# DLRM tower: gathered embeddings, pairwise bilinear interactions, three-layer perceptron

A Trainium2 kernel in raw Bass, and a series of changes to it. Each change is traced through the code, then its result is given.

The batch of 2048 is processed in eight chunks of 256. For each chunk the Pool gathers 32 fields of embedding rows into `rows`, ScalarE and VectorE split them into high and low halves, and TensorE transposes them for 72 bilinear events per chunk. In the first chunk the kernel matrix is also built in `split_k`, in 31 pieces of 1024 columns: the sync queue loads two `staging` slots, ScalarE copies the high half, and VectorE or the Pool subtracts to make the low half. VectorE multiplies each event's PSUM tile by a leaf into `prod`, `select` sums the products into `zacc`, and the perceptron of a chunk runs during the next one, the last chunk's at the end. Every engine has its own program, and counting semaphores alone order them.

## The inputs

The reference program's inputs, by name, type and shape:

~~~text
dense_ctx: float32 [2048, 16]
ids: int32 [2048, 32]
tbl_0: float32 [1000, 64]
tbl_1: float32 [1000, 64]
tbl_2: float32 [12500, 64]
tbl_3: float32 [125000, 64]
tbl_4: float32 [1250, 64]
tbl_5: float32 [125000, 64]
tbl_6: float32 [125000, 64]
tbl_7: float32 [12500, 64]
tbl_8: float32 [1000, 64]
tbl_9: float32 [1250, 64]
tbl_10: float32 [12500, 64]
tbl_11: float32 [12500, 64]
tbl_12: float32 [1250, 64]
tbl_13: float32 [12500, 64]
tbl_14: float32 [1000, 64]
tbl_15: float32 [12500, 64]
tbl_16: float32 [1250, 64]
tbl_17: float32 [1250, 64]
tbl_18: float32 [1000, 64]
tbl_19: float32 [1000, 64]
tbl_20: float32 [1250, 64]
tbl_21: float32 [12500, 64]
tbl_22: float32 [1000, 64]
tbl_23: float32 [1000, 64]
tbl_24: float32 [1250, 64]
tbl_25: float32 [1250, 64]
tbl_26: float32 [12500, 64]
tbl_27: float32 [1000, 64]
tbl_28: float32 [1000, 64]
tbl_29: float32 [1250, 64]
tbl_30: float32 [1000, 64]
tbl_31: float32 [1000, 64]
W_top1: float32 [512, 512]
b_top1: float32 [512]
W_top2: float32 [512, 256]
b_top2: float32 [256]
W_top3: float32 [256, 1]
L0_rec_kernel: float32 [64, 496, 64]
~~~

## The kernel

This version passes the check below.

~~~python
import numpy as np
import concourse.bass as bass
from concourse import mybir
from contextlib import ExitStack
F32 = mybir.dt.float32
F32R = mybir.dt.float32r
U32 = mybir.dt.uint32
ALU = mybir.AluOpType
ACT = mybir.ActivationFunctionType
B = 2048
F = 32
D = 64
H = D // 2
N1, N2 = 512, 256
CTX = 16
NB = 256
NCH = B // NB
BT = NB // 128
GF = 4
NG = F // GF
NP = F // 2
KCOLS = F * (F - 1) // 2 * D
KPIECE = 1024
NPIECE = KCOLS // KPIECE
POOL_PIECES = range(14, 19)
NZ = 4
XR, PR, UR, ER, SR, WR = 3, 6, 4, 4, 2, 2
LAG = 5
FOLD_EVERY = 2
SELW = 64
LEAVES = (4, 3, 2, 1)
FC = 512
def owner_columns():
    at, col = {}, 0
    for i in range(F):
        for g in [i // GF] + list(range(i // GF)):
            n = min(GF, i - GF * g)
            at[i, g] = (col, n)
            col += 2 * n * H
    return at
class Event:
    def __init__(self, kind, pair, leaf):
        self.kind, self.pair, self.leaf = kind, pair, leaf
        self.owners = {"cross": [(0, 0, 4), (1, 1, 4)], "inner": [(0, 0, 2), (1, 1, 3)],
                       "single": [(0, 1, 1)]}[kind]
def event_plan():
    events = []
    for g in range(NG):
        a, b = 2 * g, 2 * g + 1
        cross = [[Event("cross", m, leaf) for leaf in range(g)] for m in (a, b)]
        inner, single = Event("inner", b, g), Event("single", a, g)
        if g == NG - 1:
            events += cross[0] + [single] + cross[1] + [inner]
        elif g == 5:
            events += cross[0] + [inner, single] + cross[1]
        else:
            events += cross[0] + cross[1] + [inner, single]
    d, inner_slot = 0, {}
    for ev in events:
        if ev.kind != "single":
            ev.slot = d
            d += 1
            if ev.kind == "inner":
                inner_slot[ev.leaf] = ev.slot
    for ev in events:
        if ev.kind == "single":
            ev.slot = inner_slot[ev.leaf]
    assert d == NZ * 16
    return events, inner_slot
EVENTS, INNER_SLOT = event_plan()
NE = len(EVENTS)
NBATCH = NE // 2
SLOTS = NZ * 16
def z_place(slot, owner, k):
    return slot // 16, 32 * (2 * (slot % 2) + owner) + 4 * (slot // 2 % 8) + k
Z_LAST = [max(n // 2 for n, ev in enumerate(EVENTS) if ev.slot // 16 == z) for z in range(NZ)]
assert all(EVENTS[2 * b + 2].slot // 16 == z + 1 for z, b in enumerate(Z_LAST[:-1]))
PREFETCH = [("U", 0, 58), ("U", 1, 60), ("U", 2, 65), ("Q", 0, 66), ("Q", 1, 68)]
PREPS = [("U", 3, 0), ("U", 4, 2), ("U", 5, 3), ("Q", 2, 4)]
for _g in range(3, NG):
    PREPS += [("U", 2 * _g, _g * (_g - 1)), ("U", 2 * _g + 1, _g * (_g - 1) + 2), ("Q", _g, _g * (_g - 1) + 4)]
NPREP = len(PREFETCH) + len(PREPS)
ORDER = {(k, n): i for i, (k, n, _) in enumerate(PREFETCH + PREPS)}
SPLITS = {m: e - 2 for k, m, e in PREPS if k == "U" and m > 3}
SPLITS_NEXT = {0: 56, 1: 58, 2: 63, 3: 70}
MLP_AT = [7, 9, 11, 13, 15, 17, 19]
TAIL_WEIGHTS_AT = 50
WEIGHTS_AT = [1, 3, 8, 10, 12, 14]
M1, M2 = N1 // 128, N2 // 128
NMLP = M1 + M2 + 1
FOLDED = [b for b in range(NBATCH - LAG // 2) if b % FOLD_EVERY == FOLD_EVERY - 1
          and all(ev.kind == "cross" for ev in EVENTS[2 * b:2 * b + 2])]
NFOLD = len(FOLDED)
LAST_EVENT = {m: max(n for n, ev in enumerate(EVENTS) if ev.pair == m) for m in range(NP)}
LAST_LEAF = {g: max(n for n, ev in enumerate(EVENTS) if ev.leaf == g) for g in range(NG)}
FIRST_EVENT = {m: min(n for n, ev in enumerate(EVENTS) if ev.pair == m) for m in range(NP)}
FIRST_LEAF = {g: min(n for n, ev in enumerate(EVENTS) if ev.leaf == g) for g in range(NG)}
KAT = owner_columns()
def pieces_needed(e):
    end = max(KAT[2 * ev.pair + f, ev.leaf][0] + KAT[2 * ev.pair + f, ev.leaf][1] * H + 128
              for ev in EVENTS[:e + 1] for _, f, _ in ev.owners)
    return min(NPIECE, -(-end // KPIECE))
def pieces_at(e):
    before = 0 if e < 0 else pieces_needed(min(e + 3, NE - 1))
    upto = pieces_needed(min(e + 4, NE - 1)) if e < NE - 1 else NPIECE
    return range(before, upto)
def pool_pieces(n):
    return sum(p < n for p in POOL_PIECES)
def count(chunk, per_chunk, k):
    return chunk * per_chunk + k
def positive(chunk, per_chunk, k):
    return not isinstance(chunk, int) or count(chunk, per_chunk, k) > 0
def dlrm_tower(nc, dense_t, ids, tables, w1, b1, w2, b2, w3, kmat, ident_in, sel_in, out):
    ids_v = ids.rearrange("(c t p) f -> c p t f", t=BT, p=128)
    dense_v = dense_t.rearrange("f (c b) -> c f b", b=NB)
    out_v = out.rearrange("(c b) o -> c o b", b=NB)
    ctx = ExitStack()
    with ctx:
        def sb(name, shape, dt=F32):
            return ctx.enter_context(nc.sbuf_tensor(name, shape, dt))
        def sem(name):
            return ctx.enter_context(nc.semaphore(name))
        split_k = sb("split_k", [128, KCOLS], F32R)
        leaf_q = sb("leaf_q", [128, NG, 2 * NB])
        emb_hl = sb("emb_hl", [128, UR, 2, NB], F32R)
        emb_lh = sb("emb_lh", [128, UR, 2, NB], F32R)
        rows_hl = sb("rows_hl", [128, 2, BT, 2, 2 * D])
        rows = sb("rows", [128, ER, BT, GF, D])
        prod = sb("prod", [128, PR, 2, 2, NB])
        zs = sb("zs", [128, NZ, NB])
        spare = sb("spare", [128, SR * KPIECE])
        weights = spare[:, 0:WR * NZ * 128].rearrange("p (r k n) -> p r k n", r=WR, k=NZ)
        h1 = spare[:, WR * NZ * 128:].rearrange("p (m b) -> p m b", m=M1)
        sel = sb("sel", [128, len(LEAVES), SELW])
        ident = sb("ident", [128, 128])
        ids_sb = sb("ids_sb", [128, BT, F], U32)
        b1_sb = sb("b1_sb", [128, M1])
        b2_sb = sb("b2_sb", [128, M2])
        w3_sb = sb("w3_sb", [128, M2])
        h2 = zs[:, 0:M2, :]
        y_row = h1[0:1, 0, :]
        tiles = [ctx.enter_context(nc.psum_tensor(f"tile{i}", [128, 2 * FC], F32)) for i in range(XR)]
        zacc = ctx.enter_context(nc.psum_tensor("zacc", [128, FC], F32))
        misc = ctx.enter_context(nc.psum_tensor("misc", [128, FC], F32))
        consts_in = sem("consts_in")
        weights_in = [sem(f"weights_in{i}") for i in range(WR)]
        ids_in = sem("ids_in")
        slot_free = sem("slot_free")
        block_free = sem("block_free")
        row_ready = sem("row_ready")
        gathered = [sem(f"gathered{i}") for i in range(ER)]
        staged = [sem(f"staged{i}") for i in range(SR)]
        k_high = sem("k_high")
        k_low = sem("k_low")
        k_low_pool = sem("k_low_pool")
        high_made = sem("high_made")
        low_made = sem("low_made")
        prep_filled = sem("prep_filled")
        prep_kept = sem("prep_kept")
        swapped = [sem(f"swapped{i}") for i in range(UR)]
        tile_done = sem("tile_done")
        mult_done = sem("mult_done")
        folded = sem("folded")
        selected = sem("selected")
        z_kept = sem("z_kept")
        dense_in = sem("dense_in")
        tail_weights_in = sem("tail_weights_in")
        mlp_filled = sem("mlp_filled")
        mlp_kept = sem("mlp_kept")
        out_stored = sem("out_stored")
        block = ctx.enter_context(nc.Block())
        def staging(p):
            return spare[:, (p % SR) * KPIECE:(p % SR + 1) * KPIECE]
        def tail_bank(step):
            return [tiles[0][:, 0:FC], tiles[0][:, FC:], tiles[1][:, 0:FC], tiles[1][:, FC:],
                    misc[:, :], zacc[:, :], tiles[2][:, 0:FC]][step]
        def tail_weights(step):
            place = rows[:, step].rearrange("p t f d -> p (t f d)") if step < ER \
                else rows_hl[:, step - ER].rearrange("p t f d -> p (t f d)")
            return place.rearrange("p (k n) -> p k n", k=NZ)
        @block.gpsimd
        def _(pool):
            def load_ids(c):
                pool.dma_start(ids_sb[:], ids_v[c]).then_inc(ids_in, 16)
                pool.wait_ge(ids_in, count(c, 16, 16))
            def gather(c, g):
                prev, pg = (c, g - ER) if g >= ER else (c - 1, g - ER + NG)
                if positive(prev, NP, 2 * pg + 2):
                    pool.wait_ge(low_made, count(prev, NP, 2 * pg + 2))
                if positive(prev, NPREP, ORDER["Q", pg] + 1):
                    pool.wait_ge(prep_filled, count(prev, NPREP, ORDER["Q", pg] + 1))
                pool.sem_inc(slot_free, 1)
                for f in range(GF):
                    for t in range(BT):
                        field = GF * g + f
                        pool.indirect_dma_start(
                            rows[:, g % ER, t, f, :], None, tables[field],
                            bass.IndirectOffsetOnAxis(ap=ids_sb[:, t, field:field + 1], axis=0),
                        ).then_inc(gathered[g % ER], 16)
            def k_low_part(p):
                pool.wait_ge(k_high, p + 1)
                part = split_k[D:2 * D, p * KPIECE:(p + 1) * KPIECE]
                nc.gpsimd.tensor_tensor(part, staging(p)[D:2 * D], part.bitcast(F32),
                                        ALU.subtract).then_inc(k_low_pool, 1)
            def chunk(c, first, last):
                for g in range(2, NG):
                    gather(c, g)
                if first:
                    for g in range(NG - ER, NG):
                        pool.wait_ge(gathered[g % ER], 2 * GF * BT * 16)
                    for p in POOL_PIECES:
                        k_low_part(p)
                    pool.wait_ge(k_low_pool, len(POOL_PIECES))
                if not last:
                    for g in range(NG - ER, NG):
                        pool.wait_ge(gathered[g % ER], count(c, 2 * GF * BT * 16, 2 * GF * BT * 16))
                    load_ids(c + 1)
                    gather(c + 1, 0)
                    gather(c + 1, 1)
            load_ids(0)
            gather(0, 0)
            gather(0, 1)
            chunk(0, True, False)
            with pool.Fori(1, NCH - 1) as c:
                chunk(c, False, False)
            chunk(NCH - 1, False, True)
        @block.sync
        def _(sp):
            def stage(p):
                before = p - SR
                if before in POOL_PIECES:
                    sp.wait_ge(k_low_pool, pool_pieces(before + 1))
                elif before >= 0:
                    sp.wait_ge(k_low, before + 1 - pool_pieces(before + 1))
                src = kmat[:, p * KPIECE:(p + 1) * KPIECE]
                sp.dma_start(staging(p)[0:D], src).then_inc(staged[p % SR], 16)
                sp.dma_start(staging(p)[D:2 * D], src).then_inc(staged[p % SR], 16)
            def swap(c, m):
                sp.wait_ge(prep_kept, count(c, NPREP, ORDER["U", m] + 1))
                s = m % UR
                sp.dma_start(emb_lh[0:D, s].bitcast(F32), emb_hl[D:2 * D, s].bitcast(F32)).then_inc(swapped[s], 16)
                sp.dma_start(emb_lh[D:2 * D, s].bitcast(F32), emb_hl[0:D, s].bitcast(F32)).then_inc(swapped[s], 16)
            def load_dense(c, z):
                sp.wait_ge(z_kept, count(c, NZ, z + 1))
                sp.sem_inc(block_free, 1)
                for g, slot in INNER_SLOT.items():
                    if slot // 16 == z:
                        row = z_place(slot, 0, 3)[1]
                        sp.dma_start(zs[row:row + 33:32, z, :], dense_v[c, 2 * g:2 * g + 2, :]).then_inc(dense_in, 16)
            def load_weights(c, step):
                if step >= WR:
                    sp.wait_ge(mlp_filled, count(c, NMLP, step - WR + 1))
                src = w1[step] if step < M1 else w2[step - M1]
                sp.dma_start(weights[:, step % WR], src).then_inc(weights_in[step % WR], 16)
            def store(c):
                sp.wait_ge(mlp_kept, count(c, NMLP, NMLP))
                sp.sem_inc(row_ready, 1)
                sp.dma_start(out_v[c], y_row).then_inc(out_stored, 16)
            def chunk(c, first, last):
                for e in range(NE):
                    if first:
                        for p in pieces_at(e):
                            if p + SR < NPIECE:
                                stage(p + SR)
                    for kind, m, at in PREPS:
                        if kind == "U" and at == e:
                            swap(c, m)
                    for kind, m, at in PREFETCH:
                        if kind == "U" and at == e and not last:
                            swap(c + 1, m)
                    for z in range(NZ):
                        if e == 2 * Z_LAST[z] + LAG:
                            load_dense(c, z)
                        if e == 2 * Z_LAST[z] + LAG - NE and not first:
                            load_dense(c - 1, z)
                    if e == TAIL_WEIGHTS_AT and last:
                        sp.wait_ge(prep_filled, count(c, NPREP, NPREP))
                        for step in range(M1 + M2):
                            src = w1[step] if step < M1 else w2[step - M1]
                            sp.dma_start(tail_weights(step), src).then_inc(tail_weights_in, 16)
                    if e in WEIGHTS_AT and not first:
                        load_weights(c - 1, WEIGHTS_AT.index(e))
                    if e == MLP_AT[-1] and not first:
                        store(c - 1)
            for p in range(SR):
                stage(p)
            sp.dma_start(ident[:], ident_in).then_inc(consts_in, 16)
            sp.dma_start(sel[:], sel_in).then_inc(consts_in, 16)
            sp.dma_start(b1_sb[:], b1).then_inc(consts_in, 16)
            sp.dma_start(b2_sb[:], b2).then_inc(consts_in, 16)
            sp.dma_start(w3_sb[:], w3).then_inc(consts_in, 16)
            for p in pieces_at(-1):
                if p + SR < NPIECE:
                    stage(p + SR)
            for m in range(3):
                swap(0, m)
            chunk(0, True, False)
            sp.wait_ge(k_low, NPIECE - len(POOL_PIECES))
            with sp.Fori(1, NCH - 1) as c:
                chunk(c, False, False)
            chunk(NCH - 1, False, True)
            load_dense(NCH - 1, NZ - 1)
            store(NCH - 1)
            sp.wait_ge(out_stored, 16 * NCH)
        @block.scalar
        def _(act):
            def k_high_part(p):
                act.wait_ge(staged[p % SR], 32 * (p // SR + 1))
                nc.scalar.copy(split_k[:, p * KPIECE:(p + 1) * KPIECE], staging(p)).then_inc(k_high, 1)
            def high_part(c, m):
                g = m // 2
                act.wait_ge(gathered[g % ER], count(c, 2 * GF * BT * 16, (g // ER + 1) * GF * BT * 16))
                prev, pm = (c, m - 2) if m >= 2 else (c - 1, m - 2 + NP)
                if positive(prev, NPREP, ORDER["U", pm] + 1):
                    act.wait_ge(prep_filled, count(prev, NPREP, ORDER["U", pm] + 1))
                f = GF // 2 * (m % 2)
                nc.scalar.copy(rows_hl[:, m % 2, :, :, 0:D].bitcast(F32R),
                               rows[:, g % ER, :, f:f + 2, :]).then_inc(high_made, 1)
            def keep_prep(c, kind, n):
                act.wait_ge(prep_filled, count(c, NPREP, ORDER[kind, n] + 1))
                if kind == "U":
                    prev, pm = (c, n - UR) if n >= UR else (c - 1, n - UR + NP)
                    if positive(prev, NE, LAST_EVENT[pm] + 1):
                        act.wait_ge(tile_done, count(prev, NE, LAST_EVENT[pm] + 1))
                    nc.scalar.copy(emb_hl[:, n % UR].rearrange("p f b -> p (f b)"), misc[:, :]).then_inc(prep_kept, 1)
                else:
                    if positive(c - 1, NE, LAST_LEAF[n] + 1):
                        act.wait_ge(mult_done, count(c - 1, NE, LAST_LEAF[n] + 1))
                    nc.scalar.copy(leaf_q[:, n], misc[:, :]).then_inc(prep_kept, 1)
            def keep_z(c, z):
                act.wait_ge(selected, count(c, NBATCH, Z_LAST[z] + 1))
                if positive(c, NMLP, 0):
                    act.wait_ge(mlp_filled, count(c, NMLP, 0))
                nc.scalar.copy(zs[:, z, :], zacc[:, 0:NB]).then_inc(z_kept, 1)
            def keep_mlp(c, step, bank):
                act.wait_ge(mlp_filled, count(c, NMLP, step + 1))
                if step < M1:
                    if step == 0:
                        if positive(c, 16, 0):
                            act.wait_ge(out_stored, count(c, 16, 0))
                    nc.scalar.activation(h1[:, step, :], bank[:, 0:NB], ACT.Relu,
                                         bias=b1_sb[:, step:step + 1]).then_inc(mlp_kept, 1)
                elif step < M1 + M2:
                    k = step - M1
                    nc.scalar.activation(h2[:, k, :], bank[:, 0:NB], ACT.Relu,
                                         bias=b2_sb[:, k:k + 1]).then_inc(mlp_kept, 1)
                else:
                    nc.scalar.copy(y_row, bank[0:1, 0:NB]).then_inc(mlp_kept, 1)
            def chunk(c, first, last):
                for e in range(NE):
                    for m, at in SPLITS.items():
                        if at == e:
                            high_part(c, m)
                    for m, at in SPLITS_NEXT.items():
                        if at == e and not last:
                            high_part(c + 1, m)
                    if first:
                        for p in pieces_at(e):
                            k_high_part(p)
                    for z in range(NZ):
                        if e == 2 * Z_LAST[z] + LAG:
                            keep_z(c, z)
                        if e == 2 * Z_LAST[z] + LAG - NE and not first:
                            keep_z(c - 1, z)
                    for kind, n, at in PREPS:
                        if at == e:
                            keep_prep(c, kind, n)
                    for kind, n, at in PREFETCH:
                        if at == e and not last:
                            keep_prep(c + 1, kind, n)
                    if e in MLP_AT and not first:
                        keep_mlp(c - 1, MLP_AT.index(e), misc[:, :])
            for p in pieces_at(-1):
                k_high_part(p)
            high_part(0, 0)
            high_part(0, 1)
            keep_prep(0, "U", 0)
            high_part(0, 2)
            keep_prep(0, "U", 1)
            keep_prep(0, "U", 2)
            keep_prep(0, "Q", 0)
            high_part(0, 3)
            keep_prep(0, "Q", 1)
            act.wait_ge(consts_in, 16 * 5)
            chunk(0, True, False)
            with act.Fori(1, NCH - 1) as c:
                chunk(c, False, False)
            chunk(NCH - 1, False, True)
            keep_z(NCH - 1, NZ - 1)
            for step in range(NMLP):
                keep_mlp(NCH - 1, step, tail_bank(step))
        @block.vector
        def _(dve):
            def k_low_part(p):
                dve.wait_ge(k_high, p + 1)
                part = split_k[D:2 * D, p * KPIECE:(p + 1) * KPIECE]
                nc.vector.tensor_tensor(part, staging(p)[D:2 * D], part.bitcast(F32),
                                        ALU.subtract).then_inc(k_low, 1)
            def low_part(c, m):
                dve.wait_ge(high_made, count(c, NP, m + 1))
                f = GF // 2 * (m % 2)
                nc.vector.tensor_tensor(rows_hl[:, m % 2, :, :, D:2 * D], rows[:, m // 2 % ER, :, f:f + 2, :],
                                        rows_hl[:, m % 2, :, :, 0:D], ALU.subtract).then_inc(low_made, 1)
            def multiply(c, e):
                ev = EVENTS[e]
                n = len(ev.owners)
                if e == FIRST_LEAF[ev.leaf]:
                    dve.wait_ge(prep_kept, count(c, NPREP, ORDER["Q", ev.leaf] + 1))
                if positive(c, NBATCH, (e - PR) // 2 + 1):
                    dve.wait_ge(selected, count(c, NBATCH, (e - PR) // 2 + 1))
                dve.wait_ge(tile_done, count(c, NE, e + 1))
                leaf = leaf_q[:, ev.leaf:ev.leaf + 1, :]
                nc.vector.tensor_tensor(
                    prod[:, e % PR, 0:n].rearrange("p o h b -> p o (h b)"),
                    tiles[e % XR][:, 0:n * FC].rearrange("p (o x) -> p o x", o=n),
                    leaf.to_broadcast([128, n, 2 * NB]) if n > 1 else leaf,
                    ALU.mult).then_inc(mult_done, 1)
            def fold(c, b):
                dve.wait_ge(mult_done, count(c, NE, 2 * b + 2))
                s = 2 * b % PR
                nc.vector.tensor_tensor(prod[:, s:s + 2, :, 0], prod[:, s:s + 2, :, 0], prod[:, s:s + 2, :, 1],
                                        ALU.add).then_inc(folded, 1)
            def chunk(c, first, last):
                for e in range(NE):
                    multiply(c, e)
                    if e // 2 in FOLDED and e % 2 and not first:
                        fold(c, e // 2)
                    for m, at in SPLITS.items():
                        if at == e:
                            low_part(c, m)
                    for m, at in SPLITS_NEXT.items():
                        if at == e and not last:
                            low_part(c + 1, m)
                    if first:
                        for p in pieces_at(e):
                            if p not in POOL_PIECES:
                                k_low_part(p)
            for p in pieces_at(-1):
                k_low_part(p)
            for m in range(4):
                low_part(0, m)
            chunk(0, True, False)
            with dve.Fori(1, NCH - 1) as c:
                chunk(c, False, False)
            chunk(NCH - 1, False, True)
        @block.tensor
        def _(pe):
            def bilinear(c, e, first):
                ev = EVENTS[e]
                if e == FIRST_EVENT[ev.pair] or ev.kind == "single":
                    pe.wait_ge(prep_kept, count(c, NPREP, ORDER["U", ev.pair] + 1))
                    if positive(c, 32 * NP // UR, 32 * (ev.pair // UR + 1)):
                        pe.wait_ge(swapped[ev.pair % UR], count(c, 32 * NP // UR, 32 * (ev.pair // UR + 1)))
                if first:
                    n = pool_pieces(pieces_needed(e))
                    pe.wait_ge(k_low, pieces_needed(e) - n)
                    if n:
                        pe.wait_ge(k_low_pool, n)
                if positive(c, NE, e - XR + 1):
                    pe.wait_ge(mult_done, count(c, NE, e - XR + 1))
                for o, f, _ in ev.owners:
                    col, n = KAT[2 * ev.pair + f, ev.leaf]
                    for half in range(2):
                        at = col + half * n * H
                        dst = tiles[e % XR][:, o * FC + half * NB:o * FC + (half + 1) * NB]
                        nc.tensor.matmul(dst, split_k[:, at:at + 128], emb_hl[:, ev.pair % UR, f, :],
                                         start=True, stop=False)
                        last = nc.tensor.matmul(dst, split_k[:, at:at + 128], emb_lh[:, ev.pair % UR, f, :],
                                                start=False, stop=True)
                last.then_inc(tile_done, 1)
            def select(c, b, folds=True):
                pair = [2 * b, 2 * b + 1]
                z = EVENTS[pair[0]].slot // 16
                pe.wait_ge(mult_done, count(c, NE, 2 * b + 2))
                if b == (Z_LAST[z - 1] + 1 if z else 0):
                    if positive(c, NZ, z):
                        pe.wait_ge(z_kept, count(c, NZ, z))
                halves = 2
                if b in FOLDED and folds:
                    halves = 1
                    pe.wait_ge(folded, count(c - 1, NFOLD, FOLDED.index(b) + 1))
                todo = []
                for half in range(halves):
                    for e in pair:
                        ev = EVENTS[e]
                        for o, _, live in ev.owners:
                            todo.append((half, e, o, live))
                for half, e, o, live in todo:
                    ev = EVENTS[e]
                    strip = z_place(ev.slot, o, 0)[1] // 32
                    row = 4 * (ev.slot // 2 % 8) + (2 if ev.kind == "single" else 0)
                    use = [(n, h, oo) for n, x in enumerate(EVENTS) for h in range(1 if n // 2 in FOLDED and folds else 2) for oo, _, _ in x.owners
                           if x.slot // 16 == z and z_place(x.slot, oo, 0)[1] // 32 == strip]
                    key = lambda t: (t[0] // 2, t[1], t[0], t[2])
                    first, final = min(use, key=key), max(use, key=key)
                    last = nc.tensor.matmul(
                        zacc[32 * strip:32 * strip + 32, 0:NB],
                        sel[:, LEAVES.index(live), 32 - row:64 - row], prod[:, e % PR, o, half, :],
                        start=(e, half, o) == first, stop=(e, half, o) == final)
                last.then_inc(selected, 1)
            def prepare(c, kind, n):
                if positive(c, NPREP, ORDER[kind, n]):
                    pe.wait_ge(prep_kept, count(c, NPREP, ORDER[kind, n]))
                if kind == "U":
                    pe.wait_ge(low_made, count(c, NP, n + 1))
                    for f in range(2):
                        for t in range(BT):
                            at = f * NB + t * 128
                            last = nc.tensor.transpose(misc[:, at:at + 128], rows_hl[:, n % 2, t, f, :], ident[:])
                else:
                    pe.wait_ge(gathered[n % ER], count(c, 2 * GF * BT * 16, (n // ER + 1) * GF * BT * 16))
                    for half in range(2):
                        for t in range(BT):
                            at = half * NB + t * 128
                            last = nc.tensor.transpose(misc[:, at:at + 128],
                                                       rows[:, n % ER, t].rearrange("p f d -> p (f d)")[:, half::2],
                                                       ident[:])
                last.then_inc(prep_filled, 1)
            def perceptron(c, step):
                if positive(c, NMLP, step):
                    pe.wait_ge(mlp_kept, count(c, NMLP, step))
                if step < M1 + M2:
                    uses = (M1 + M2) // WR
                    pe.wait_ge(weights_in[step % WR], count(c, 16 * uses, 16 * (step // WR + 1)))
                if step < M1:
                    if step == 0:
                        pe.wait_ge(z_kept, count(c, NZ, NZ))
                        pe.wait_ge(dense_in, count(c, 16 * NG, 16 * NG))
                    for z in range(NZ):
                        last = nc.tensor.matmul(misc[:, 0:NB], weights[:, step % WR, z, :],
                                                zs[:, z, :], start=(z == 0), stop=(z == NZ - 1))
                elif step < M1 + M2:
                    for k in range(M1):
                        last = nc.tensor.matmul(misc[:, 0:NB], weights[:, step % WR, k, :],
                                                h1[:, k, :], start=(k == 0), stop=(k == M1 - 1))
                else:
                    for k in range(M2):
                        last = nc.tensor.matmul(misc[0:1, 0:NB], w3_sb[:, k:k + 1], h2[:, k, :],
                                                start=(k == 0), stop=(k == M2 - 1))
                last.then_inc(mlp_filled, 1)
            def chunk(c, first, last):
                for e in range(NE):
                    bilinear(c, e, first)
                    if e % 2 and e >= LAG:
                        select(c, (e - LAG) // 2, not first)
                    elif e % 2 and not first:
                        select(c - 1, (e - LAG) // 2 + NBATCH)
                    for kind, n, at in PREPS:
                        if at == e:
                            if not first:
                                before = sum(x < e for x in MLP_AT)
                                if positive(c - 1, NMLP, before):
                                    pe.wait_ge(mlp_kept, count(c - 1, NMLP, before))
                            prepare(c, kind, n)
                    for kind, n, at in PREFETCH:
                        if at == e and not last:
                            prepare(c + 1, kind, n)
                    if e in MLP_AT and not first:
                        before = len(PREFETCH) + sum(x <= e for _, _, x in PREPS)
                        if positive(c, NPREP, before):
                            pe.wait_ge(prep_kept, count(c, NPREP, before))
                        perceptron(c - 1, MLP_AT.index(e))
            pe.wait_ge(consts_in, 16 * 5)
            for kind, n, _ in PREFETCH:
                prepare(0, kind, n)
            chunk(0, True, False)
            with pe.Fori(1, NCH - 1) as c:
                chunk(c, False, False)
            chunk(NCH - 1, False, True)
            c, z = NCH - 1, NZ - 1
            def first_layer(step, blocks):
                for k in blocks:
                    last = nc.tensor.matmul(tail_bank(step)[:, 0:NB], tail_weights(step)[:, k, :], zs[:, k, :],
                                            start=(k == 0), stop=(k == z))
                return last
            for b in range(NBATCH - LAG // 2, NBATCH - 1):
                select(c, b)
            pe.wait_ge(tail_weights_in, 16 * (M1 + M2))
            pe.wait_ge(z_kept, count(c, NZ, z))
            pe.wait_ge(dense_in, count(c, 16 * NG, 16 * sum(slot // 16 < z for slot in INNER_SLOT.values())))
            pe.wait_ge(mult_done, count(c, NE, NE - 2))
            first_layer(0, range(z))
            first_layer(1, range(z))
            select(c, NBATCH - 1)
            first_layer(2, range(z))
            first_layer(3, range(z))
            pe.wait_ge(z_kept, count(c, NZ, NZ))
            pe.wait_ge(dense_in, count(c, 16 * NG, 16 * NG))
            for step in range(M1):
                first_layer(step, [z]).then_inc(mlp_filled, 1)
            for step in range(M1, M1 + M2):
                for k in range(M1):
                    pe.wait_ge(mlp_kept, count(c, NMLP, k + 1))
                    last = nc.tensor.matmul(tail_bank(step)[:, 0:NB], tail_weights(step)[:, k, :], h1[:, k, :],
                                            start=(k == 0), stop=(k == M1 - 1))
                last.then_inc(mlp_filled, 1)
            for k in range(M2):
                pe.wait_ge(mlp_kept, count(c, NMLP, M1 + k + 1))
                last = nc.tensor.matmul(tail_bank(NMLP - 1)[0:1, 0:NB], w3_sb[:, k:k + 1], h2[:, k, :],
                                        start=(k == 0), stop=(k == M2 - 1))
            last.then_inc(mlp_filled, 1)
def layouts():
    def pair_number(j, i):
        return j * (2 * F - j - 1) // 2 + i - j - 1
    col_n, col_e = np.zeros(KCOLS, np.int64), np.zeros(KCOLS, np.int64)
    for (i, g), (col, n) in KAT.items():
        for half in range(2):
            for k in range(n):
                at = col + (half * n + k) * H
                col_n[at:at + H] = pair_number(GF * g + k, i)
                col_e[at:at + H] = 2 * np.arange(H) + half
    w1_row = np.full((128, NZ), -1, np.int64)
    for ev in EVENTS:
        for o, f, live in ev.owners:
            for k in range(live):
                z, row = z_place(ev.slot, o, k + (2 if ev.kind == "single" else 0))
                w1_row[row, z] = pair_number(GF * ev.leaf + k, 2 * ev.pair + f)
    for g, slot in INNER_SLOT.items():
        for o in range(2):
            z, row = z_place(slot, o, 3)
            w1_row[row, z] = F * (F - 1) // 2 + 2 * g + o
    assert sorted(w1_row.ravel()) == list(range(N1))
    sel = np.zeros((128, len(LEAVES), SELW), np.float32)
    for n, live in enumerate(LEAVES):
        for p in range(live * H):
            sel[p, n, 32 + p // H] = 1.0
    return col_n, col_e, w1_row, sel
def kernel(**inputs):
    import concourse.bacc as _bacc
    from concourse.bass_utils import run_bass_kernel_spmd as _run
    col_n, col_e, w1_row, sel = layouts()
    get = lambda name: np.asarray(inputs[name])
    arrays = {
        "dense_t": np.ascontiguousarray(get("dense_ctx").T),
        "ids": np.ascontiguousarray(get("ids")),
        "w1": np.ascontiguousarray(get("W_top1")[w1_row].reshape(128, NZ, M1, 128).transpose(2, 0, 1, 3)),
        "b1": np.ascontiguousarray(get("b_top1").reshape(M1, 128).T),
        "w2": np.ascontiguousarray(get("W_top2").reshape(M1, 128, M2, 128).transpose(2, 1, 0, 3)),
        "b2": np.ascontiguousarray(get("b_top2").reshape(M2, 128).T),
        "w3": np.ascontiguousarray(get("W_top3").reshape(M2, 128).T),
        "kmat": np.ascontiguousarray(get("L0_rec_kernel")[:, col_n, col_e]),
        "ident": np.eye(128, dtype=np.float32),
        "sel": sel,
    }
    for f in range(F):
        arrays[f"tbl_{f}"] = np.ascontiguousarray(get(f"tbl_{f}"))
    nc = _bacc.Bacc("TRN2", target_bir_lowering=False, num_devices=1)
    aps = {}
    for name, a in arrays.items():
        dt = U32 if name == "ids" else mybir.dt.from_np(a.dtype)
        aps[name] = nc.dram_tensor("in_" + name, a.shape, dt, kind="ExternalInput").ap()
    arrays["ids"] = arrays["ids"].view(np.uint32)
    out = nc.dram_tensor("out", (B, 1), F32, kind="ExternalOutput").ap()
    dlrm_tower(nc, aps["dense_t"], aps["ids"], [aps[f"tbl_{f}"] for f in range(F)], aps["w1"], aps["b1"],
               aps["w2"], aps["b2"], aps["w3"], aps["kmat"], aps["ident"], aps["sel"], out)
    r = _run(nc, [{"in_" + name: a for name, a in arrays.items()}], core_ids=[0])
    return r.results[0]["out"]
~~~

## The check

Each version is built for the chip and then run in the instruction-level simulator with its race detector on. The run must end, and the outputs must be finite and agree with the reference within bounds. A version can fail by a data race (a PSUM bank conflict among them), a semaphore race, a deadlock, NaN or inf, wrong values, a read of memory that it has not written, or a refusal by the build. The simulator fills memory that was never written with NaN and refuses most reads of bytes that still belong to an earlier tile.

## Change 1, to the kernel above

~~~diff
--- before.py
+++ after.py
@@ -22,7 +22,7 @@
 KCOLS = F * (F - 1) // 2 * D
 KPIECE = 1024
 NPIECE = KCOLS // KPIECE
-POOL_PIECES = range(14, 19)
+POOL_PIECES = range(14, 25)
 NZ = 4
 XR, PR, UR, ER, SR, WR = 3, 6, 4, 4, 2, 2
 LAG = 5
@@ -206,11 +206,8 @@
                 for g in range(2, NG):
                     gather(c, g)
                 if first:
-                    for g in range(NG - ER, NG):
-                        pool.wait_ge(gathered[g % ER], 2 * GF * BT * 16)
                     for p in POOL_PIECES:
                         k_low_part(p)
-                    pool.wait_ge(k_low_pool, len(POOL_PIECES))
                 if not last:
                     for g in range(NG - ER, NG):
                         pool.wait_ge(gathered[g % ER], count(c, 2 * GF * BT * 16, 2 * GF * BT * 16))
~~~

The change widens `POOL_PIECES` to pieces 14 to 24 and deletes the Pool's first-chunk waits on `gathered` before its `k_low_part` calls and on `k_low_pool` after them. Two things are to be checked: whether every reader of the Pool's `split_k` pieces and every rewriter of their `staging` is ordered by `k_low_pool`, and whether `load_ids(c + 1)` overwrites `ids_sb` only after all gathers using it have landed.

`stage(16)` waits for `k_low_pool` at 1 and `stage(26)` for 11; `bilinear` asks for 1 from event 33 and 11 from event 56. The Pool increments once per piece, in order, so readers and rewriters are ordered. `load_ids(c + 1)` still follows four `gathered` waits for 256, so `ids_sb` is safe.

The open step is from `gather(0, 7)` to `k_low_part(14)`. The gather of field 31 reads its `ids_sb` column on 128 partitions, with 64 to 79 on Q7 core 4. The subtract's operands begin at partition 64, so those sixteen are the first of its instruction and fall to core 0. The Trainium skill's "GPSIMD Engine Reference" says that consecutive Pool instructions are no barrier between cores. The only wait between the two is `k_high` at 15; ScalarE copies piece 14 at step 29 and first waits for group 7 in `high_part(0, 14)`, at step 40. So `gathered[3]` is known at 128, through `low_made` at 8, and not at 256.

Both cores can read those partitions together, which can corrupt data or hang the engine. The deleted `k_low_pool` wait opens a like gap before `gather(1, 0)`, later in the program.

Verdict: it fails with a data race.

Result: the version failed with a data race.

~~~text
RaceCondition: Serialization hazard (Pool instruction with Q7 core 4 reading SBUF partitions 64-79 then Pool instruction with Q7 core 0 reading SBUF partitions 64-79): the earlier instruction completes at semaphore $110 >= 256 and engine Pool has only waited for $110 >= 128 when the current instruction issues; two Q7 cores both reading, or both writing, the same 16 SBUF partitions at the same time can corrupt data and hang the Pool engine (seen on trn2 hardware). Make the Pool engine wait for the earlier instruction's completion before it issues the current one.
Earlier instruction:
[cut]
~~~

## Change 2, to the kernel above

~~~diff
--- before.py
+++ after.py
@@ -22,11 +22,11 @@
 KCOLS = F * (F - 1) // 2 * D
 KPIECE = 1024
 NPIECE = KCOLS // KPIECE
-POOL_PIECES = range(14, 19)
+POOL_PIECES = range(14, 25)
 NZ = 4
 XR, PR, UR, ER, SR, WR = 3, 6, 4, 4, 2, 2
 LAG = 5
-FOLD_EVERY = 2
+FOLD_EVERY = 3
 SELW = 64
 LEAVES = (4, 3, 2, 1)
 FC = 512
~~~

The change gives the Pool pieces 14 to 24 of the `split_k` low halves and raises `FOLD_EVERY` from 2 to 3. Two things are to be checked: whether the Pool, behind its gathers and `gathered` waits, reaches each piece without a circular wait through `k_high`, `k_low_pool` and `tile_done`, and whether `fold` and `select` agree on `FOLDED` and the `folded` counts.

`gather(0, 7)` waits for `low_made` at 8 and `prep_filled` at 12, which VectorE and TensorE reach at steps 6 and 10, before any piece from 14 on is needed. The `gathered` waits for 256 then need only landed transfers. Subtract `p` waits for `k_high` at `p + 1`. ScalarE copies piece 14 at step 29 and piece 24 at step 52, while `bilinear` first needs them at events 33 and 56, and ScalarE's step `e` waits for TensorE no further than event `e`. `stage(p)` waits for piece `p - 2`. Followed back, these waits lead to lower pieces and earlier events. The next chunk's rows are first wanted at step 56, so no circle closes.

`FOLDED` becomes 8, 11, 20, 23, 26, 29 and 32, so `NFOLD` is 7. VectorE folds in chunks 1 to 7, and `select` waits for `count(c - 1, NFOLD, FOLDED.index(b) + 1)`, the same numbering. In chunk 0 `folds` is False and both halves are read. Its batches 34 and 35, selected with the default, lie outside `FOLDED`, whose range ends at 33.

Verdict: it passes the check.

Result: the version passed the check.

## Change 3, to the kernel above

~~~diff
--- before.py
+++ after.py
@@ -22,7 +22,7 @@
 KCOLS = F * (F - 1) // 2 * D
 KPIECE = 1024
 NPIECE = KCOLS // KPIECE
-POOL_PIECES = range(14, 19)
+POOL_PIECES = range(14, 14)
 NZ = 4
 XR, PR, UR, ER, SR, WR = 3, 6, 4, 4, 2, 2
 LAG = 5
~~~

The change empties `POOL_PIECES`, so the Vector engine computes the low half of every `split_k` piece and nothing increments `k_low_pool`. Two things are to be checked: whether every remaining wait on `k_low_pool`, including the Pool's wait for `len(POOL_PIECES)`, is legal and satisfied at zero, and whether the `k_low` counts in `stage` and `bilinear` match a Vector engine that makes all `NPIECE` pieces in order.

`pool_pieces(n)` is now 0 for every `n`. In `bilinear` the wait on `k_low_pool` stands under `if n:` and is not emitted, and in `stage` the test `before in POOL_PIECES` is never true. What remains is `pool.wait_ge(k_low_pool, len(POOL_PIECES))`, a wait for at least 0, which a counter at 0 meets. The kernel already waits at zero elsewhere: in the first trip of `pe.Fori`, `perceptron(c - 1, 0)` waits for `mlp_kept` at 0. The Pool goes on to `load_ids(1)` after its `gathered` waits.

VectorE makes pieces 0 to 30 in order, as the `pieces_at` ranges run on from one another, and increments `k_low` 31 times. `stage(p)` waits for `p - 1`, so piece `p - 2` has left the slot; its subtract waited for `k_high`, so ScalarE's read is over too. `bilinear` waits for `pieces_needed(e)`, and VectorE makes those pieces by step `e - 4`, needing only events up to `e - 4`. The sync queue waits for 31 before `weights` overwrites `spare`. All counts match.

Verdict: it passes the check.

Result: the version passed the check.

## Change 4, on top of change 2

~~~diff
--- before.py
+++ after.py
@@ -22,7 +22,7 @@
 KCOLS = F * (F - 1) // 2 * D
 KPIECE = 1024
 NPIECE = KCOLS // KPIECE
-POOL_PIECES = range(14, 25)
+POOL_PIECES = range(14, 19)
 NZ = 4
 XR, PR, UR, ER, SR, WR = 3, 6, 4, 4, 2, 2
 LAG = 5
~~~

The change returns pieces 19 to 24 from the Pool to the Vector engine, while `FOLD_EVERY` stays at 3. Two things are to be checked: whether the `k_low` and `k_low_pool` counts in `stage` and `bilinear` name the right pieces under the new split, and whether `select` opens and closes each `zacc` strip once per block of 16 slots with every third batch eligible for `FOLDED`.

VectorE makes pieces 0 to 13 and 19 to 30, which is 26 increments of `k_low`; the Pool makes 14 to 18, five of `k_low_pool`. `stage(20)` reuses the slot of piece 18 and waits for `k_low_pool` at 5. `stage(21)` follows piece 19 and waits for `k_low` at 20 - 5 = 15, which is VectorE's fifteenth piece, 19. Event 42 is the first to need 20 pieces, and `bilinear` asks for 15 and 5. Before `spare` is reused, the sync queue waits for `k_low` at 26. Each count names its piece.

`FOLDED` is 8, 11, 20, 23, 26, 29 and 32. `todo` runs by half, event and owner inside a batch, and `key` sorts by batch, half, event and owner, so `min` and `max` are the first and last matmuls issued. `use` drops half 1 by the same test as `halves`. Batch 26, for example, closes all four strips of block 2: in half 0 when folded, in half 1 in chunk 0. Block 3 closes in batch 35, which is never folded. A strip is one 32-partition quadrant, so its one `start` clears no other strip.

Verdict: it passes the check.

Result: the version passed the check.
